# Rotary cross-attention and quantised feed-forward block, pipelined over 16 batches

A Trainium2 kernel in raw Bass, and a series of changes to it. Each change is traced through the code, then its result is given.

The kernel takes 16 batches through seven stages, `S_NORM` to `S_FFN`, as a software pipeline: at step `s` a stage works on batch `s - stage`, and most buffers have two slots chosen by `st.ring`. The scalar engine (ACT) and the vector engine (DVE) each run a body of eight turns `g` per step, beside GpSimd, the sync engine's DMAs and the tensor engine. Apart from the one-time preparation, nearly every dependency, also between two instructions of one engine, is a semaphore that grows by a fixed amount per batch: `st.wait(eng, sem, stage, per, k)` waits for `per * (s - stage) + k`. The tensor engine puts sixteen kinds of result, `XT` to `YY`, into three shared PSUM banks, and `claim` waits until the previous piece in the same bank has been read. `PIECE_BANK` gives the bank of each piece.

## The inputs

The reference program's inputs, by name, type and shape:

~~~text
x: float32 [16, 128, 256]
ctx_1024: float32 [16, 128, 128]
fside_BxSx2_0: float32 [16, 128, 2]
L0_xattn_Wq: float32 [256, 256]
L0_xattn_Wkv: float32 [128, 512]
L0_xattn_Wout: float32 [256, 256]
L0_xattn_bout: float32 [256]
L0_ffn_W1: float32 [1024, 256]
L0_ffn_b1: float32 [1024]
L0_ffn_W2: float32 [256, 1024]
L0_ffn_b2: float32 [256]
L0_ffn_s_act1: float32 [1]
L0_ffn_s_act2: float32 [1]
~~~

## The kernel

This version passes the check below. Parts that the changes do not touch are left out, as marked.

~~~python
import numpy as np
import concourse.bass as bass
from concourse import mybir
from contextlib import ExitStack
F32 = mybir.dt.float32
F32R = mybir.dt.float32r
BF16 = mybir.dt.bfloat16
I16 = mybir.dt.int16
I32 = mybir.dt.int32
ALU = mybir.AluOpType
ACT = mybir.ActivationFunctionType
AX = mybir.AxisListType
BATCH, TOK, DIM, CTX, HEADS, FFN = 16, 128, 256, 128, 32, 1024
HD = DIM // HEADS
GROUPS = HEADS // 4
DC = DIM // 128
FC = FFN // 128
EPS = 1e-5
SCALE = 1.0 / float(np.sqrt(np.float32(HD)))
QMIN, QMAX, HMAX = -8.0, 7.0, 15.0
ROPE_FREQ = float(np.float32(10000.0) ** np.float32(-0.5))
TWO_PI_HI = 6.28125
TWO_PI_MID = float(np.float32(2 * np.pi - 6.28125) - np.float32(2 * np.pi - 6.28125) % np.float32(2.0 ** -21))
TWO_PI_LO = float(2 * np.pi - 6.28125 - TWO_PI_MID)
SIN_LIMIT = 3.1415925
S_NORM, S_PROJ, S_STACK, S_MAX, S_ATT, S_OUT, S_FFN = range(7)
STEPS = BATCH + S_FFN
LOOP_FROM, LOOP_TO = S_FFN + 2, BATCH
XT, SQ0, MX1, QK, SQ1, XQ, AT1, H0, SK0, MX0, AT2, VV, H1, SK1, WO, YY = range(16)
PIECES = 16
PIECE_BANK = (1, 2, 0, 1, 2, 0, 1, 0, 2, 1, 0, 2, 1, 2, 0, 0)
EXPO = 4
WEIGHT_SLOTS = [2 * GROUPS + 6, 2 * GROUPS + 7, 3 * GROUPS + 1, 3 * GROUPS + 2]
LAG = 2
LOADS = ((0, 1), (1, 2), (2, 4), (4, 8), (8, 16))
NEG_ROW = 96 + 3 * HD
VREG = 3
class Step:
    def __init__(self, it, s, looped, held=None):
        self.it, self.s, self.looped = it, s, looped
        self.held = {} if held is None else held
    def value(self, per_turn, at):
        return self.held.get((per_turn, at), per_turn * self.it + at)
    def hold(self, eng, stage, per, k):
        if self.looped:
            key = (2 * per, per * (self.s - stage) + k)
            if key not in self.held:
                reg = eng.alloc_register()
                eng.reg_add(reg, key[0] * self.it, key[1])
                self.held[key] = eng.snap(reg)
    def has(self, stage):
        return self.looped or 0 <= self.s - stage < BATCH
    def ring(self, stage):
        return (self.s - stage) % 2
    def batch(self, stage):
        return self.value(2, self.s - stage) if self.looped else self.s - stage
    def wait(self, eng, sem, stage, per, k):
        at = per * (self.s - stage) + k
        if self.looped:
            assert at > 0
            eng.wait_ge(sem, self.value(2 * per, at))
        elif at > 0:
            eng.wait_ge(sem, at)
    def wait_dma(self, eng, sems, stage, per, back=0):
# ... lines 65 to 69 left out
        elif at > 0:
            eng.wait_ge(sem, at)
def run_steps(eng, body, hold=None):
    for s in range(LOOP_FROM):
        body(Step(0, s, False))
# ... lines 75 to 84 left out
def bcast(ap, axis, n):
    ap = ap.unsqueeze(axis)
    shape = list(ap.shape)
    shape[axis] = n
    return ap.broadcast_to(shape)
def xattn_ffn_kernel(nc, x, ctx_in, pos, wq_d, wkv_d, wout_d, bout_d, w1_d, b1_d, w2_d, b2_d, s1_d, s2_d, out_d):
    stack = ExitStack()
    with stack:
        def sb(name, shape, dt=F32):
            return stack.enter_context(nc.sbuf_tensor(name, shape, dt))
        def sem(name):
            return stack.enter_context(nc.semaphore(name))
        def sems(name, n=2):
            return [sem(f"{name}{i}") for i in range(n)]
# ... lines 99 to 184 left out
        def bank(name):
            return stack.enter_context(nc.psum_tensor(name, [128, 512], F32))
# ... lines 187 to 265 left out
        def copy_wT(eng, n):
            src = ps_exp[n % 2][:, 0:256].bitcast(BF16).rearrange("p (f c) -> p f c", f=4)
            which, c, quarter = n // 4, n // 2 % 2, n % 2
            fs = slice(4 * quarter, 4 * quarter + 4)
            dst = w1T[:, c, fs, :] if which == 0 else w2T[:, fs, 128 * c:128 * c + 128]
            eng.wait_ge(wT_in_psum, n + 1)
            copy = eng.tensor_copy if eng is nc.vector else eng.copy
            copy(dst, src).then_inc(wT_ready[n % 2], 1)
        def copy_queries(eng, st, half):
            r = st.ring(S_STACK)
            st.wait(eng, q_in_psum, S_STACK, 2, half + 1)
            st.wait_dma(eng, diag_placed[half], S_STACK, 64, back=1)
            copy = eng.tensor_copy if eng is nc.vector else eng.copy
            copy(q_comp[:, r, 4 * half:4 * half + 4, :],
                 ps_misc[PIECE_BANK[(SQ0, SQ1)[half]]][:, :].rearrange("p (g t) -> p g t", g=4)).then_inc(q_ready[half], 1)
        w_flat = [w1[:, :, :].rearrange("p c d -> p (c d)"), w2[:, :, :].rearrange("p c f -> p (c f)")]
        out_pairs = out_d.rearrange("(k two) t d -> k t two d", two=2)
        def norm_early(st):
            return not st.looped and st.s < 4
        def wait_loaded(eng, st, stage):
            if not st.looped:
                b = st.s - stage
                for n, (lo, hi) in enumerate(LOADS):
                    if lo == b or (st.s == LOOP_FROM - 1 and lo > b):
                        eng.wait_ge(loaded[n], 16)
        def all_rows(ap):
            return bcast(ap, 0, 128)
        @block.sync
        def _(sp):
            def load(n):
                lo, hi = LOADS[n]
                sp.dma_start(x_all[:, lo:hi, :], x[lo:hi].rearrange("b t d -> t b d")).then_inc(loaded[n], 16)
            def load_context(st):
                r, b = st.ring(S_NORM), st.batch(S_NORM)
                st.wait(sp, xT_in_psum, S_NORM, 1, -1)
                sp.dma_start(c_in[:, r, :], ctx_in[b]).then_inc(c_loaded[r], 16)
            def place_queries(st, half):
                r = st.ring(S_STACK)
                gs = slice(4 * half, 4 * half + 4)
                st.wait(sp, q_ready[half], S_STACK, 1, 1)
                st.wait(sp, exp_scores, S_STACK, GROUPS, 4 * half + 4 - 2 * GROUPS)
                if not st.looped and half == 0 and st.s < S_STACK + 2:
                    sp.wait_ge(zeros_ready, r + 1)
# ... lines 309 to 312 left out
            def place_maxima(st, half, stage):
                r = st.ring(stage)
                st.wait(sp, mxT_ready, stage, 2, half + 1)
                dst = q_diag[NEG_ROW:NEG_ROW + 1, r, 4 * half:4 * half + 4, :].rearrange("o g (j t) -> o (g j) t", j=4)
                sp.dma_start(dst.bitcast(F32), mxT[:, r, half, :].bitcast(F32)).then_inc(neg_placed[half][r], 16)
            def store(st):
                st.wait(sp, y_ready, S_FFN, 1, 1)
                pair = st.value(1, (st.s - S_FFN) // 2)
                sp.dma_start(out_pairs[pair], y[:, :, :]).then_inc(stored, 16)
# ... lines 322 to 356 left out
            def hold(st):
                for half in range(2):
                    st.hold(sp, S_STACK, GROUPS, 4 * half + 4 - 2 * GROUPS)
            run_steps(sp, body, hold)
            sp.wait_ge(stored, 16 * BATCH // 2)
        LATE = 16 * 6
        EARLY = 16 * 3
        POS = sem("pos_loaded")
        @block.gpsimd
        def _(pool):
# ... lines 367 to 377 left out
            def split_weight(n, lo, full, hi):
                pool.wait_ge(w_hi_ready, n + 1)
                pool.tensor_tensor(lo, full, hi, ALU.subtract).then_inc(w_lo_ready, 1)
            def clear_diagonal(r):
                pool.memset(q_diag[:, r, :, :].bitcast(I32), 0).then_inc(zeros_ready, 1)
            def fill_strips():
                pool.memset(v_strip[:, :, :, :], 0.0).then_inc(strips_ready, 1)
                pool.wait_ge(strips_ready, 1)
                for s in range(VREG):
                    for g in range(s, GROUPS, VREG):
                        ins = pool.memset(v_strip[:, :, 4 * g:4 * g + 4, 9 * s + HD:9 * s + HD + 1], 1.0)
                ins.then_inc(strips_ready, 1)
            def norm(st):
                r = st.ring(S_NORM)
                st.wait(pool, var1_ready, S_NORM, 1, 1)
                st.wait(pool, xn_ready, S_NORM, 1, -1)
                pool.tensor_tensor(rstd1[:, r, :], var1[:, r, :], minus_half[:, :], ALU.pow).then_inc(rstd1_ready, 1)
            def rotate(st):
                r = st.ring(S_PROJ)
                st.wait(pool, rope_terms, S_PROJ, 3, 3)
                st.wait(pool, hi_ready, S_PROJ, 2, -2)
                st.wait(pool, lo_ready, S_PROJ, 2, -2)
                pool.tensor_tensor(rot[:, r, :], by_cos[:, :], by_sin[:, :], ALU.add).then_inc(rot_ready, 1)
            def split_low(st, n):
                r = st.ring(S_PROJ)
                rows, at = (q_rows, k_rows)[n], (16, 8)[n]
                st.wait(pool, hi_ready, S_PROJ, 2, n + 1)
                src = rot[:, r, n * DIM:(n + 1) * DIM].rearrange("p (h d) -> p h d", d=HD)
                pool.tensor_tensor(rows[:, r, :, at:at + HD], src, rows[:, r, :, 0:HD], ALU.subtract)\
                    .then_inc(lo_ready, 1)
# ... lines 408 to 422 left out
            def residual_bias(st):
                r = st.ring(S_ATT)
                wait_loaded(pool, st, S_ATT)
                if not st.looped and st.s == S_ATT:
                    pool.wait_ge(late_loaded, LATE)
                st.wait(pool, x2_ready, S_ATT, 1, -1)
                pool.tensor_tensor(x_b[:, r, :], x_all[:, st.batch(S_ATT), :], bout[:, :], ALU.add).then_inc(x_b_ready, 1)
            def norm2(st):
                r = st.ring(S_OUT)
                st.wait(pool, var2_ready, S_OUT, 1, 1)
                st.wait(pool, xq_ready, S_OUT, 1, -1)
                pool.tensor_tensor(rstd2[:, r, :], var2[:, r, :], minus_half[:, :], ALU.pow).then_inc(rstd2_ready, 1)
            def output_bias(st):
                r = st.ring(S_OUT)
                st.wait(pool, x2_ready, S_OUT, 1, 1)
                st.wait(pool, y_ready, S_OUT, 1, -1)
                pool.tensor_tensor(x2_b[:, r, :], x2[:, r, :], b2q[:, :], ALU.add).then_inc(x2_b_ready, 1)
            def body(st):
                if not st.looped and st.s == S_OUT:
# ... lines 442 to 473 left out
        def _(act):
# ... lines 475 to 477 left out
            act.wait_ge(early_loaded, EARLY)
            act.copy(wq_hi[:, :, :], wq[:, :, :]).then_inc(w_hi_ready, 1)
            act.copy(wkv_hi[:, :], wkv[:, :]).then_inc(w_hi_ready, 1)
            def copy_xT(st):
                r = st.ring(S_PROJ)
                st.wait(act, xT_in_psum, S_PROJ, 1, 1)
                st.wait(act, v_in_psum, S_PROJ, 1, -1)
                act.copy(xT_hi[:, r, :], ps_misc[PIECE_BANK[XT]][:, 0:DIM + CTX]).then_inc(xT_hi_ready, 1)
            def split_high(st, n):
# ... lines 487 to 492 left out
                rows = (q_rows, k_rows)[n][:, r, :, :].bitcast(F32R).rearrange("p h (c d) -> p h c d", d=HD)
                act.copy(rows[:, :, 0:2, :] if n == 0 else rows[:, :, 0:3:2, :], src).then_inc(hi_ready, 1)
            def copy_v(st):
                r = st.ring(S_PROJ)
                st.wait(act, v_in_psum, S_PROJ, 1, 1)
                st.wait(act, v_ready, S_PROJ, 1, -1)
                act.copy(v_comp[:, r, :], ps_misc[PIECE_BANK[VV]][:, 0:DIM]).then_inc(v_copied, 1)
            def copy_keys(st, half):
                r = st.ring(S_STACK)
                st.wait(act, k_in_psum, S_STACK, 2, half + 1)
                st.wait(act, exp_scores, S_STACK, GROUPS, 4 * half + 4 - 2 * GROUPS)
                act.copy(k_stack[:, r, 4 * half:4 * half + 4, :],
                         ps_misc[PIECE_BANK[(SK0, SK1)[half]]][:, :].rearrange("p (g t) -> p g t", g=4)).then_inc(k_ready, 1)
            def exponentials(st, g):
                st.wait(act, exp_scores, S_ATT, GROUPS, g + 1)
                st.wait(act, av_done, S_ATT, GROUPS, g + 1 - EXPO)
                act.activation(expo[:, g % EXPO, :], ps_exp[g % 2][:, :], ACT.Exp, scale=SCALE).then_inc(exp_done, 1)
            def copy_av(st):
                r = st.ring(S_OUT)
                st.wait(act, av_done, S_OUT, GROUPS, GROUPS)
                st.wait(act, attn_in_psum, S_OUT, 1, -1)
                act.copy(av[:, r, :], ps_av[:, 0:384]).then_inc(av_copied, 1)
            def copy_attnT(st):
                r = st.ring(S_OUT)
                st.wait(act, attnT_in_psum, S_OUT, 1, 1)
                st.wait(act, wo_in_psum, S_OUT, 1, -1)
                act.copy(attnT_hi[:, r, :], ps_misc[PIECE_BANK[AT2]][:, 0:DIM]).then_inc(attnT_hi_ready, 1)
            def copy_xqT(st):
                r = st.ring(S_FFN)
                st.wait(act, xqT_in_psum, S_FFN, 1, 1)
                st.wait(act, h_in_psum, S_FFN, 2, -2)
                act.copy(xqT[:, r, :], ps_misc[PIECE_BANK[XQ]][:, 0:DIM // 2].bitcast(BF16)).then_inc(xqT_ready, 1)
            def relu(st, half):
                r = st.ring(S_FFN)
                st.wait(act, h_in_psum, S_FFN, 2, half + 1)
                st.wait(act, hq_ready, S_FFN, 2, half - 3)
                if not st.looped and st.s == S_FFN and half == 0:
                    act.wait_ge(bias_ready, 2)
                for c in range(4):
                    f = 4 * half + c
                    ins = act.activation(h_i[:, r, f, :], ps_misc[PIECE_BANK[(H0, H1)[half]]][:, 128 * c:128 * c + 128],
                                         ACT.Relu, bias=b1q[:, f:f + 1], scale=relu_scale[:, :])
                ins.then_inc(relu_done, 1)
            def body(st):
                for g in range(GROUPS):
# ... lines 538 to 543 left out
                    if st.has(S_ATT):
                        exponentials(st, g)
                    if g == 0 and st.has(S_STACK):
                        copy_queries(act, st, 0)
                    if g == 0 and not st.looped and st.s == S_PROJ:
                        act.wait_ge(ang_ready, 1)
                        act.activation(trig[:, :, :], red[:, 3, :, :], ACT.Sin).then_inc(trig_ready, 1)
                    if g == 3 and not st.looped and st.s == 3:
                        act.wait_ge(late_loaded, LATE)
                        act.copy(wout_hi[:, :, :], wout[:, :, :]).then_inc(w_hi_ready, 1)
                    before = st.s * GROUPS + g - 1
                    if not st.looped and before in WEIGHT_SLOTS:
                        copy_wT(act, 2 * WEIGHT_SLOTS.index(before) + 1)
                    if g == 2 and st.has(S_FFN):
                        copy_xqT(st)
                    if g == 3 and st.has(S_FFN):
                        relu(st, 0)
                    if g == 4 and st.has(S_STACK):
                        copy_keys(st, 0)
                    if g == 4 and st.has(S_PROJ):
                        split_high(st, 0)
                    if g == 5 and st.has(S_PROJ):
                        copy_v(st)
                    if g == 5 and st.has(S_FFN):
                        relu(st, 1)
                    if g == 6 and st.has(S_PROJ):
                        split_high(st, 1)
                    if g == 6 and st.has(S_STACK):
                        copy_keys(st, 1)
            run_steps(act, body)
        @block.vector
        def _(dve):
            steps = [0]
            def link(ins, chain):
                steps[0] += 1
                ins.then_inc(chain, 1)
                dve.wait_ge(chain, steps[0])
            def rope_tables():
                dve.wait_ge(POS, 16)
                for f, freq in enumerate((1.0, ROPE_FREQ)):
                    link(dve.tensor_scalar(ang[:, :, :, f], pos_sb[:, :, :], freq, None, ALU.mult), rope_step)
                angles = ang[:, :, :, :].rearrange("p b a f -> p (b a f)")
# ... lines 586 to 599 left out
            def spread_tables():
                dve.wait_ge(trig_ready, 1)
                sine = trig[:, 0, :].rearrange("p (b f) -> p b f", b=BATCH)
                cosine = trig[:, 1, :].rearrange("p (b f) -> p b f", b=BATCH)
                dve.tensor_copy(cos8[:, :, :, 0], cosine)
                dve.tensor_copy(cos8[:, :, :, 1], cosine)
                dve.tensor_scalar(sin_neg[:, :, :], sine, -1.0, None, ALU.mult)
                link(dve.tensor_copy(sin_pos[:, :, :], sine), rope_step)
            def weight_maxima(n):
                dve.wait_ge(w_loaded, 32)
                dve.tensor_reduce(out=wmax[:, n:n + 1], in_=w_flat[n], axis=AX.X, op=ALU.max,
                                  apply_absolute_value=True).then_inc(wmax_ready, 1)
            def prepare_levels():
                steps[0] = 0
                dve.wait_ge(wmax_shared, 1)
                link(dve.reciprocal(r_wmax[:, :], wmax_all[:, :]), wprep)
                link(dve.tensor_scalar(w_levels[:, :], r_wmax[:, :], QMAX, None, ALU.mult), wprep)
            def quantise_weights(n):
                link(dve.tensor_scalar(w_i[n][:, :], w_flat[n], w_levels[:, n:n + 1], None, ALU.mult), wprep)
                dve.tensor_scalar(w_q[n][:, :], w_i[n][:, :], QMIN, QMAX, ALU.max, ALU.min).then_inc(wq_ready, 1)
            def prepare_scales():
                dve.wait_ge(late_loaded, LATE)
                link(dve.reciprocal(r_act[:, :], s_act[:, :]), wprep)
                link(dve.tensor_scalar(w_scale[:, :], wmax_all[:, :], 1.0 / QMAX, None, ALU.mult), wprep)
                link(dve.tensor_tensor(h_scale[:, :], w_scale[:, :], s_act[:, :], ALU.mult), wprep)
                link(dve.reciprocal(r_h_scale[:, :], h_scale[:, :]), wprep)
                link(dve.tensor_tensor(relu_scale[:, :], h_scale[:, 0:1], r_act[:, 1:2], ALU.mult), wprep)
            def round_b2():
                link(dve.tensor_scalar(b2i[:, :], b2[:, :], r_h_scale[:, 1:2], None, ALU.mult), wprep)
                dve.tensor_scalar(b2q[:, :], b2i[:, :], h_scale[:, 1:2], None, ALU.mult).then_inc(bias_ready, 1)
            def round_b1():
                link(dve.tensor_scalar(b1i[:, :], b1[:, :], r_h_scale[:, 0:1], None, ALU.mult), wprep)
                dve.tensor_scalar(b1q[:, :], b1i[:, :], relu_scale[:, :], None, ALU.mult).then_inc(bias_ready, 1)
            def norm1_stats(st):
                r = st.ring(S_NORM)
                wait_loaded(dve, st, S_NORM)
                dve.bn_stats(bn1[:, r, :], x_all[:, st.batch(S_NORM), :]).then_inc(ln1_step, 1)
            def norm1_moments(st):
                r = st.ring(S_NORM)
                dve.bn_aggr(mv1[:, r, :], bn1[:, r, :]).then_inc(ln1_step, 1)
                st.wait(dve, ln1_step, S_NORM, 2, 2)
                st.wait(dve, rstd1_ready, S_NORM, 1, -1)
                dve.tensor_scalar(var1[:, r, :], mv1[:, r, 1:2], EPS, None, ALU.add).then_inc(var1_ready, 1)
            def norm1(st):
                r = st.ring(S_NORM)
                st.wait(dve, rstd1_ready, S_NORM, 1, 1)
                st.wait(dve, xT_in_psum, S_NORM, 1, -1)
                dve.tensor_scalar(xn[:, r, :], x_all[:, st.batch(S_NORM), :], mv1[:, r, 0:1], rstd1[:, r, :],
                                  ALU.subtract, ALU.mult).then_inc(xn_ready, 1)
            def split_xT(st):
                r = st.ring(S_PROJ)
                st.wait(dve, xT_hi_ready, S_PROJ, 1, 1)
                st.wait(dve, v_in_psum, S_PROJ, 1, -1)
                dve.tensor_tensor(xT_lo[:, r, :], ps_misc[PIECE_BANK[XT]][:, 0:DIM + CTX],
                                  xT_hi[:, r, :].bitcast(F32), ALU.subtract).then_inc(xT_lo_ready, 1)
            def split_attnT(st):
                r = st.ring(S_OUT)
                st.wait(dve, attnT_hi_ready, S_OUT, 1, 1)
                st.wait(dve, wo_in_psum, S_OUT, 1, -1)
                dve.tensor_tensor(attnT_lo[:, r, :], ps_misc[PIECE_BANK[AT2]][:, 0:DIM],
                                  attnT_hi[:, r, :].bitcast(F32), ALU.subtract).then_inc(attnT_lo_ready, 1)
            def rope(st):
                r, b = st.ring(S_PROJ), st.batch(S_PROJ)
                st.wait(dve, qk_in_psum, S_PROJ, 1, 1)
                st.wait(dve, rot_ready, S_PROJ, 1, 0)
                ps = ps_misc[PIECE_BANK[QK]][:, :]
                cos_b = bcast(cos8[:, b, :, :].rearrange("p f c -> p (f c)"), 1, 2 * HEADS)
                dve.tensor_tensor(by_cos[:, :].rearrange("p (h d) -> p h d", d=HD),
                                  ps.rearrange("p (h d) -> p h d", d=HD), cos_b, ALU.mult).then_inc(rope_terms, 1)
                pairs_in = ps.rearrange("p (h f c) -> p h f c", f=4, c=2)
                pairs_out = by_sin[:, :].rearrange("p (h f c) -> p h f c", f=4, c=2)
                for c, s in enumerate((sin_neg, sin_pos)):
                    dve.tensor_tensor(pairs_out[:, :, :, c], pairs_in[:, :, :, 1 - c],
                                      bcast(s[:, b, :], 1, 2 * HEADS), ALU.mult).then_inc(rope_terms, 1)
            def maxima(st, g):
                r = st.ring(S_MAX)
                st.wait(dve, max_scores, S_MAX, GROUPS, g + 1)
                if g == 0:
                    st.wait(dve, mx_in_psum, S_MAX, 2, -2)
                dve.tensor_reduce(out=mx[:, r, 4 * g:4 * g + 4],
                                  in_=ps_max[g % 2][:, :].rearrange("p (h k) -> p h k", h=4),
                                  axis=AX.X, op=ALU.max).then_inc(max_done, 1)
            def copy_maxima(st, half, stage):
                r = st.ring(stage)
                st.wait(dve, mx_in_psum, stage, 2, half + 1)
                st.wait_dma(dve, neg_placed[half], stage, 16, back=1)
                dve.tensor_copy(mxT[:, r, half, :], ps_misc[PIECE_BANK[(MX0, MX1)[half]]][0:16, 0:128]).then_inc(mxT_ready, 1)
            def normalise(st):
                r = st.ring(S_OUT)
                st.wait(dve, attn_in_psum, S_OUT, 1, 1)
                st.wait(dve, attn_ready, S_OUT, 1, -1)
                st.wait(dve, attnT_in_psum, S_OUT, 1, -1)
                sums = ps_misc[PIECE_BANK[AT1]][:, 0:384].rearrange("p (r i c) -> p r i c", r=3, i=4)\
                    [:, :, :, HD::9]
                inverse = r_sum[:, r, :].rearrange("p (r s i) -> p r i s", r=3, s=VREG)
                ins = dve.reciprocal(inverse, sums)
                ins.then_inc(r_sum_ready, 1)
                st.wait(dve, r_sum_ready, S_OUT, 1, 1)
                for region in range(3):
                    n = min(VREG, GROUPS - VREG * region)
                    cols = ps_misc[PIECE_BANK[AT1]][:, 128 * region:128 * region + 128].rearrange("p (i c) -> p i c", i=4)
                    vals = cols[:, :, 0:9 * n].rearrange("p i (s d) -> p s i d", d=9)[:, :, :, 0:HD]
                    h = 4 * VREG * region
                    scale = bcast(r_sum[:, r, h:h + 4 * n].rearrange("p (s i) -> p s i", s=n), 3, HD)
                    dst = attn[:, r, h * HD:(h + 4 * n) * HD].rearrange("p (s i d) -> p s i d", s=n, d=HD)
                    ins = dve.tensor_tensor(dst, vals, scale, ALU.mult)
                ins.then_inc(attn_ready, 1)
            def residual(st):
                r = st.ring(S_OUT)
                st.wait(dve, wo_in_psum, S_OUT, 1, 1)
                st.wait(dve, x_b_ready, S_OUT, 1, 1)
                st.wait(dve, x2_b_ready, S_OUT, 1, -1)
                dve.tensor_tensor(x2[:, r, :], ps_misc[PIECE_BANK[WO]][:, 0:DIM], x_b[:, r, :], ALU.add).then_inc(x2_ready, 1)
                st.wait(dve, x2_ready, S_OUT, 1, 1)
                dve.bn_stats(bn2[:, r, :], x2[:, r, :]).then_inc(ln2_step, 1)
            def norm2_moments(st):
                r = st.ring(S_OUT)
                dve.bn_aggr(mv2[:, r, :], bn2[:, r, :]).then_inc(ln2_step, 1)
                st.wait(dve, ln2_step, S_OUT, 2, 2)
                st.wait(dve, rstd2_ready, S_OUT, 1, -1)
                dve.tensor_scalar(var2[:, r, :], mv2[:, r, 1:2], EPS, None, ALU.add).then_inc(var2_ready, 1)
            def quantise_x(st):
                r = st.ring(S_FFN)
                st.wait(dve, rstd2_ready, S_FFN, 1, 1)
                dve.tensor_scalar(xn2[:, r, :], x2[:, r, :], mv2[:, r, 0:1], rstd2[:, r, :],
                                  ALU.subtract, ALU.mult).then_inc(xq_step, 1)
                st.wait(dve, xq_step, S_FFN, 2, 1)
                dve.tensor_scalar(xq_i[:, r, :], xn2[:, r, :], r_act[:, 0:1], None, ALU.mult).then_inc(xq_step, 1)
                st.wait(dve, xq_step, S_FFN, 2, 2)
                st.wait(dve, xqT_in_psum, S_FFN, 1, -1)
                dve.tensor_scalar(xq[:, r, :], xq_i[:, r, :], QMIN, QMAX, ALU.max, ALU.min).then_inc(xq_ready, 1)
            def clip_h(st, half):
                r = st.ring(S_FFN)
                fs = slice(4 * half, 4 * half + 4)
                st.wait(dve, relu_done, S_FFN, 2, half + 1)
                st.wait(dve, y_in_psum, S_FFN, 1, -1)
                dve.tensor_scalar(hq[:, r, fs, :], h_i[:, r, fs, :], 0.0, HMAX, ALU.max, ALU.min).then_inc(hq_ready, 1)
            def output(st):
                r = st.ring(S_FFN)
                st.wait(dve, y_in_psum, S_FFN, 1, 1)
                st.wait(dve, x2_b_ready, S_FFN, 1, 1)
                st.wait_dma(dve, [stored, stored], S_FFN, 16, back=1)
                dve.scalar_tensor_tensor(out=y[:, r, :], in0=ps_misc[PIECE_BANK[YY]][:, 0:DIM], scalar=h_scale[:, 1:2],
                                         in1=x2_b[:, r, :], op0=ALU.mult, op1=ALU.add).then_inc(y_ready, 1)
            def while_filling(st, g):
                at = (st.s, g)
                if at == (0, 2):
                    rope_tables()
                elif at == (1, 3):
                    weight_maxima(0)
                elif at == (1, 4):
                    weight_maxima(1)
                elif at == (2, 1):
                    prepare_levels()
                elif at in ((2, 3), (2, 4)):
                    quantise_weights(g - 3)
                elif at == (4, 0):
                    prepare_scales()
                before = st.s * GROUPS + g - 1
                if before in WEIGHT_SLOTS:
                    copy_wT(dve, 2 * WEIGHT_SLOTS.index(before))
                if at == (4, 3):
                    round_b1()
                elif at == (4, 5):
                    round_b2()
            def body(st):
                for g in range(GROUPS):
                    norm_at = 0 if norm_early(st) else 4
                    if g == norm_at + 1 and st.has(S_NORM):
                        st.wait(dve, ln1_step, S_NORM, 2, 1)
                    if g == 7 and st.has(S_OUT):
                        st.wait(dve, ln2_step, S_OUT, 2, 1)
                    if st.has(S_MAX):
                        maxima(st, g)
                    if g == 0 and st.has(S_PROJ):
                        split_xT(st)
                    if g == 0 and st.has(S_FFN):
                        quantise_x(st)
                    if g == norm_at and st.has(S_NORM):
                        norm1_stats(st)
                    if g == norm_at + 1 and st.has(S_NORM):
                        norm1_moments(st)
                    if g == 1 and st.has(S_ATT):
                        copy_maxima(st, 1, S_ATT)
                    if g == 1 and not st.looped and st.s == S_PROJ:
                        spread_tables()
                    if g == 1 and st.has(S_PROJ):
                        rope(st)
                    if g == 5 and st.has(S_OUT):
                        split_attnT(st)
                    if g == norm_at + 2 and st.has(S_NORM):
                        norm1(st)
                    if not st.looped:
                        while_filling(st, g)
                    if g == 2 and st.has(S_STACK):
                        copy_queries(dve, st, 1)
                    if g == 3 and st.has(S_OUT):
                        normalise(st)
                    if g == 4 and st.has(S_MAX):
                        copy_maxima(st, 0, S_MAX)
                    if g == 4 and st.has(S_FFN):
                        clip_h(st, 0)
                    if g == 6 and st.has(S_FFN):
                        clip_h(st, 1)
                    if g == 6 and st.has(S_OUT):
                        residual(st)
                    if g == 7 and st.has(S_OUT):
                        norm2_moments(st)
                    if g == 7 and st.has(S_FFN):
                        output(st)
            run_steps(dve, body)
        @block.tensor
        def _(pe):
            def mm(out, lhsT, rhs, start=True, stop=True, **kw):
                return pe.matmul(out, lhsT, rhs, start=start, stop=stop, skip_group_check=True, **kw)
            def transpose(out, in_, idn):
                return mm(out, in_, idn, is_transpose=True)
            emptied = {
                XT: (xT_lo_ready, S_PROJ, 1, 1), SQ0: (q_ready[0], S_STACK, 1, 1), MX1: (mxT_ready, S_ATT, 2, 2),
                QK: (rope_terms, S_PROJ, 3, 3), AT1: (attn_ready, S_OUT, 1, 1), XQ: (xqT_ready, S_FFN, 1, 1),
                SQ1: (q_ready[1], S_STACK, 1, 1), H0: (relu_done, S_FFN, 2, 1), AT2: (attnT_lo_ready, S_OUT, 1, 1),
                H1: (relu_done, S_FFN, 2, 2), WO: (x2_ready, S_OUT, 1, 1), MX0: (mxT_ready, S_MAX, 2, 1),
                VV: (v_copied, S_PROJ, 1, 1), SK0: (k_ready, S_STACK, 2, 1), YY: (y_ready, S_FFN, 1, 1),
                SK1: (k_ready, S_STACK, 2, 2),
            }
            def claim(st, piece):
                bank_n = PIECE_BANK[piece]
                for back in range(1, 2 * PIECES):
                    p = (piece - back) % PIECES
                    prev = Step(st.it, st.s + (piece - back) // PIECES, st.looped, st.held)
                    s_, stage, per, k = emptied[p]
                    if PIECE_BANK[p] == bank_n and prev.has(stage):
                        prev.wait(pe, s_, stage, per, k)
                        break
                return ps_misc[bank_n]
            def transpose_x(st):
                ps, r = claim(st, XT), st.ring(S_PROJ)
                st.wait(pe, xn_ready, S_PROJ, 1, 1)
                st.wait_dma(pe, c_loaded, S_PROJ, 16)
                for c in range(DC):
                    transpose(ps[:, 128 * c:128 * c + 128], xn[:, r, 128 * c:128 * c + 128], ident[:, :])
                transpose(ps[:, DIM:DIM + CTX], c_in[:, r, :], ident[:, :]).then_inc(xT_in_psum, 1)
            def split_product(st, out, terms, lo_ready_sem, stage):
                passes = [(x_hi, w) for x_hi, _, w_hi, w_lo in terms for w in (w_hi, w_lo)]
                passes += [(x_lo, w_hi) for _, x_lo, w_hi, _ in terms]
                for n, (x_part, w_part) in enumerate(passes):
                    if n == 2 * len(terms):
                        st.wait(pe, lo_ready_sem, stage, 1, 1)
                    ins = mm(out, x_part, w_part, n == 0, n == len(passes) - 1)
                return ins
            def x_terms(r, c, w_hi, w_lo):
                cols = slice(128 * c, 128 * c + 128)
                return xT_hi[:, r, cols], xT_lo[:, r, cols], w_hi, w_lo
            def project_qk(st):
                ps, r = claim(st, QK), st.ring(S_PROJ)
                if not st.looped and st.s == S_PROJ:
                    pe.wait_ge(w_lo_ready, 2)
                st.wait(pe, xT_hi_ready, S_PROJ, 1, 1)
                keys = [x_terms(r, DC, wkv_hi[:, 0:DIM], wkv_lo[:, 0:DIM])]
                queries = [x_terms(r, c, wq_hi[:, c, :], wq_lo[:, c, :]) for c in range(DC)]
                split_product(st, ps[:, 0:DIM], queries, xT_lo_ready, S_PROJ)
                split_product(st, ps[:, DIM:2 * DIM], keys, xT_lo_ready, S_PROJ).then_inc(qk_in_psum, 1)
            def project_v(st):
                ps, r = claim(st, VV), st.ring(S_PROJ)
                values = [x_terms(r, DC, wkv_hi[:, DIM:2 * DIM], wkv_lo[:, DIM:2 * DIM])]
                split_product(st, ps[:, 0:DIM], values, xT_lo_ready, S_PROJ).then_inc(v_in_psum, 1)
            def transpose_rows(st, piece, rows, in_psum, ready, half):
                ps, r = claim(st, piece), st.ring(S_STACK)
                st.wait(pe, lo_ready, S_STACK, 2, ready)
                for g in range(4):
                    h = 4 * (4 * half + g)
                    ins = transpose(ps[:, 128 * g:128 * g + 128], rows[:, r, h:h + 4, :].rearrange("p h c -> p (h c)"),
                                    ident[:, :])
                ins.then_inc(in_psum, 1)
            def scores_for_max(st, g):
                r = st.ring(S_MAX)
                if g % 4 == 0:
                    st.wait_dma(pe, diag_placed[g // 4], S_MAX, 64)
                    st.wait(pe, k_ready, S_MAX, 2, g // 4 + 1)
                st.wait(pe, max_done, S_MAX, GROUPS, g - 1)
                keys = k_stack[:, r, g, :].bitcast(BF16).rearrange("p (t w) -> p t w", w=2)[:, :, 1]
                queries = q_diag[:, r, g, :].bitcast(BF16).rearrange("p (t w) -> p t w", w=2)[:, :, 1]
                for i in range(4):
                    rows = slice(0, 96 if i < 3 else 128)
                    ins = mm(ps_max[g % 2][:, 128 * i:128 * i + 128], queries[rows, 128 * i:128 * i + 128], keys[rows])
                ins.then_inc(max_scores, 1)
            def transpose_maxima(st, half, stage, piece):
                ps, r = claim(st, piece), st.ring(stage)
                st.wait(pe, max_done, stage, GROUPS, 4 * half + 4)
                transpose(ps[0:16, 0:128], mx[:, r, 16 * half:16 * half + 16], ident[:, :]).then_inc(mx_in_psum, 1)
            def scores_for_exp(st, g):
                r = st.ring(S_ATT)
                if g % 4 == 0:
                    st.wait_dma(pe, neg_placed[g // 4], S_ATT, 16)
                st.wait(pe, exp_done, S_ATT, GROUPS, g - 1)
                mm(ps_exp[g % 2][:, :], k_stack[:, r, g, :], q_diag[:, r, g, :]).then_inc(exp_scores, 1)
            def weigh_values(st, g, stage):
                r = st.ring(stage)
# ... lines 898 to 903 left out
                for i in range(4):
                    ins = mm(ps[32 * i:32 * i + 32, :], v_strip[:, r, 4 * g + i, :], expo[:, g % EXPO, 128 * i:128 * i + 128],
                             g % VREG == 0, g % VREG == VREG - 1 or g == GROUPS - 1)
                ins.then_inc(av_done, 1)
            def transpose_av(st):
                ps, r = claim(st, AT1), st.ring(S_OUT)
                st.wait(pe, av_copied, S_OUT, 1, 1)
                for c in range(3):
                    ins = transpose(ps[:, 128 * c:128 * c + 128], av[:, r, 128 * c:128 * c + 128], ident[:, :])
                ins.then_inc(attn_in_psum, 1)
            def transpose_attn(st):
                ps, r = claim(st, AT2), st.ring(S_OUT)
                st.wait(pe, attn_ready, S_OUT, 1, 1)
                for c in range(DC):
                    ins = transpose(ps[:, 128 * c:128 * c + 128], attn[:, r, 128 * c:128 * c + 128], ident[:, :])
                ins.then_inc(attnT_in_psum, 1)
            def project_out(st):
                ps, r = claim(st, WO), st.ring(S_OUT)
                if not st.looped and st.s == S_OUT:
                    pe.wait_ge(w_lo_ready, 3)
                st.wait(pe, attnT_hi_ready, S_OUT, 1, 1)
                terms = [(attnT_hi[:, r, 128 * c:128 * c + 128], attnT_lo[:, r, 128 * c:128 * c + 128],
                          wout_hi[:, c, :], wout_lo[:, c, :]) for c in range(DC)]
                split_product(st, ps[:, 0:DIM], terms, attnT_lo_ready, S_OUT).then_inc(wo_in_psum, 1)
            def transpose_xq(st):
                ps, r = claim(st, XQ), st.ring(S_FFN)
                st.wait(pe, xq_ready, S_FFN, 1, 1)
                for c in range(DC):
                    ins = transpose(ps[:, 64 * c:64 * c + 64].bitcast(BF16), xq[:, r, 128 * c:128 * c + 128],
                                    ident_bf[:, :])
                ins.then_inc(xqT_in_psum, 1)
            def hidden(st, half, piece):
                ps, r = claim(st, piece), st.ring(S_FFN)
                st.wait(pe, xqT_ready, S_FFN, 1, 1)
                for f in range(4):
                    for c in range(DC):
                        ins = mm(ps[:, 128 * f:128 * f + 128], w1T[:, c, 4 * half + f, :],
                                 xqT[:, r, 128 * c:128 * c + 128], c == 0, c == DC - 1)
                ins.then_inc(h_in_psum, 1)
            def project_y(st):
                ps, r = claim(st, YY), st.ring(S_FFN)
                st.wait(pe, hq_ready, S_FFN, 2, 2)
                for f in range(FC):
                    ins = mm(ps[:, 0:DIM], hq[:, r, f, :], w2T[:, f, :], f == 0, f == FC - 1)
                ins.then_inc(y_in_psum, 1)
            def transpose_weights(n):
                which, c, quarter = n // 4, n // 2 % 2, n % 2
                pe.wait_ge(wq_ready, which + 1)
                if n >= 2:
                    pe.wait_ge(wT_ready[n % 2], n // 2)
                ps = ps_exp[n % 2][:, 0:256].bitcast(BF16)
                for f in range(4):
                    fc = 4 * quarter + f
                    at = fc * DIM + 128 * c if which == 0 else c * FFN + 128 * fc
                    ins = transpose(ps[:, 128 * f:128 * f + 128], w_q[which][:, at:at + 128], ident_bf[:, :])
                ins.then_inc(wT_in_psum, 1)
# ... lines 960 to 1013 left out
_INS = ['x', 'ctx_1024', 'fside_BxSx2_0', 'L0_xattn_Wq', 'L0_xattn_Wkv', 'L0_xattn_Wout', 'L0_xattn_bout',
        'L0_ffn_W1', 'L0_ffn_b1', 'L0_ffn_W2', 'L0_ffn_b2', 'L0_ffn_s_act1', 'L0_ffn_s_act2']
def kernel(**inputs):
# ... lines 1017 to 1022 left out
    for name in _INS:
        a = _np.ascontiguousarray(inputs[name])
        arrays[f"in_{name}_dram"] = a
        args.append(nc.dram_tensor(f"in_{name}_dram", a.shape, _mybir.dt.from_np(a.dtype), kind="ExternalInput").ap())
    args.append(nc.dram_tensor("out_dram", (BATCH, TOK, DIM), _mybir.dt.float32, kind="ExternalOutput").ap())
# ... lines 1028 to 1031 left out
~~~

## The check

Each version is built for the chip and then run in the instruction-level simulator with its race detector on. The run must end, and the outputs must be finite and agree with the reference within bounds. A version can fail by a data race (a PSUM bank conflict among them), a semaphore race, a deadlock, NaN or inf, wrong values, a read of memory that it has not written, or a refusal by the build. The simulator fills memory that was never written with NaN and refuses most reads of bytes that still belong to an earlier tile.

## Change 1, to the kernel above

~~~diff
--- before.py
+++ after.py
@@ -556,6 +556,8 @@
                         copy_wT(act, 2 * WEIGHT_SLOTS.index(before) + 1)
                     if g == 2 and st.has(S_FFN):
                         copy_xqT(st)
+                    if g == 2 and st.has(S_STACK):
+                        copy_queries(act, st, 1)
                     if g == 3 and st.has(S_FFN):
                         relu(st, 0)
                     if g == 4 and st.has(S_STACK):
~~~

The change adds a call `copy_queries(act, st, 1)` at `g == 2` on the scalar engine, and leaves the vector engine's `copy_queries(dve, st, 1)` as it stands. Two things are to be checked: whether `q_ready[1]` rises per step by the amount that `place_queries` and `claim` count on, and whether all accesses to the second half of `q_comp` and to the `SQ1` bank are ordered.

`copy_queries` ends in `.then_inc(q_ready[half], 1)`. With one call on ACT and one on DVE, `q_ready[1]` rises by 2 per batch. `place_queries` waits with `st.wait(sp, q_ready[half], S_STACK, 1, 1)`, and `emptied` holds `SQ1: (q_ready[1], S_STACK, 1, 1)`. Both count 1 per batch, so a single copy releases them.

Bank 2 holds `SQ0`, `SQ1`, `SK0`, `VV` and `SK1`. At step 2, `claim` for `SK0` needs `q_ready[1]` at 1, which ACT's copy supplies. `claim` for `VV` needs `k_ready` at 1, from ACT's `copy_keys`, and then `project_v` writes bank 2. DVE's copy sits behind `rope`, `prepare_levels` and `norm1`, and its wait on `q_in_psum` at 2 covers the tensor engine's work only up to the `SQ1` transposes.

Nothing orders DVE's read of bank 2 against `project_v`, and the Trainium skill's PSUM page allows no two engines in one bank and quadrant at once. The two copies are also unordered against each other, in the bank and in `q_comp`; in the bank the late copy can meet `SK0`'s transposes as well as `project_v`.

Verdict: it fails with a data race.

Result: the version failed with a data race.

~~~text
PsumBankConflict: PSUM bank conflict (core 0): DVE READ(ps_misc2) and the earlier PE WRITE(ps_misc2) both use PSUM bank 7, partitions 0-31, and nothing orders them: the earlier instruction is PE instruction #42 and engine DVE is only synchronized with PE instructions through #35. Two engines may not access one 2048-byte PSUM bank within the same 32-partition quadrant at the same time, reads included and whether or not their bytes overlap (here partitions 0-127 on PE and 0-127 on DVE): the bank is one single-ported RAM per partition and the hardware does not arbitrate. On trn2 the NEFF runs to completion and NRT reports TRAINIUM_NC_ERROR_TYPE_PSUM_COLLISION (NRT_EXEC_COMPLETED_WITH_ERR, code 1004), a colliding read can return corrupted data and a colliding Activation or DVE write is mostly dropped; measured for every pairing of a PE write, an Activation read or write and a DVE read or write in one block, clean across quadrants and across banks. Order the two with a semaphore wait, or put them on different banks. (neuron-cc's scheduler fences such pairs, in a pass concourse does not run; Tile serializes the accesses to each PSUM bank.)
[cut]
~~~

## Change 2, to the kernel above

~~~diff
--- before.py
+++ after.py
@@ -556,6 +556,8 @@
                         copy_wT(act, 2 * WEIGHT_SLOTS.index(before) + 1)
                     if g == 2 and st.has(S_FFN):
                         copy_xqT(st)
+                    if g == 2 and st.has(S_STACK):
+                        copy_queries(act, st, 1)
                     if g == 3 and st.has(S_FFN):
                         relu(st, 0)
                     if g == 4 and st.has(S_STACK):
@@ -637,6 +639,8 @@
             def norm1_moments(st):
                 r = st.ring(S_NORM)
                 dve.bn_aggr(mv1[:, r, :], bn1[:, r, :]).then_inc(ln1_step, 1)
+            def norm1_variance(st):
+                r = st.ring(S_NORM)
                 st.wait(dve, ln1_step, S_NORM, 2, 2)
                 st.wait(dve, rstd1_ready, S_NORM, 1, -1)
                 dve.tensor_scalar(var1[:, r, :], mv1[:, r, 1:2], EPS, None, ALU.add).then_inc(var1_ready, 1)
@@ -710,6 +714,8 @@
                 st.wait(dve, x_b_ready, S_OUT, 1, 1)
                 st.wait(dve, x2_b_ready, S_OUT, 1, -1)
                 dve.tensor_tensor(x2[:, r, :], ps_misc[PIECE_BANK[WO]][:, 0:DIM], x_b[:, r, :], ALU.add).then_inc(x2_ready, 1)
+            def norm2_stats(st):
+                r = st.ring(S_OUT)
                 st.wait(dve, x2_ready, S_OUT, 1, 1)
                 dve.bn_stats(bn2[:, r, :], x2[:, r, :]).then_inc(ln2_step, 1)
             def norm2_moments(st):
@@ -718,16 +724,19 @@
                 st.wait(dve, ln2_step, S_OUT, 2, 2)
                 st.wait(dve, rstd2_ready, S_OUT, 1, -1)
                 dve.tensor_scalar(var2[:, r, :], mv2[:, r, 1:2], EPS, None, ALU.add).then_inc(var2_ready, 1)
-            def quantise_x(st):
+            def quantise_x(st, part):
                 r = st.ring(S_FFN)
-                st.wait(dve, rstd2_ready, S_FFN, 1, 1)
-                dve.tensor_scalar(xn2[:, r, :], x2[:, r, :], mv2[:, r, 0:1], rstd2[:, r, :],
-                                  ALU.subtract, ALU.mult).then_inc(xq_step, 1)
-                st.wait(dve, xq_step, S_FFN, 2, 1)
-                dve.tensor_scalar(xq_i[:, r, :], xn2[:, r, :], r_act[:, 0:1], None, ALU.mult).then_inc(xq_step, 1)
-                st.wait(dve, xq_step, S_FFN, 2, 2)
-                st.wait(dve, xqT_in_psum, S_FFN, 1, -1)
-                dve.tensor_scalar(xq[:, r, :], xq_i[:, r, :], QMIN, QMAX, ALU.max, ALU.min).then_inc(xq_ready, 1)
+                if part == 0:
+                    st.wait(dve, rstd2_ready, S_FFN, 1, 1)
+                    dve.tensor_scalar(xn2[:, r, :], x2[:, r, :], mv2[:, r, 0:1], rstd2[:, r, :],
+                                      ALU.subtract, ALU.mult).then_inc(xq_step, 1)
+                elif part == 1:
+                    st.wait(dve, xq_step, S_FFN, 2, 1)
+                    dve.tensor_scalar(xq_i[:, r, :], xn2[:, r, :], r_act[:, 0:1], None, ALU.mult).then_inc(xq_step, 1)
+                else:
+                    st.wait(dve, xq_step, S_FFN, 2, 2)
+                    st.wait(dve, xqT_in_psum, S_FFN, 1, -1)
+                    dve.tensor_scalar(xq[:, r, :], xq_i[:, r, :], QMIN, QMAX, ALU.max, ALU.min).then_inc(xq_ready, 1)
             def clip_h(st, half):
                 r = st.ring(S_FFN)
                 fs = slice(4 * half, 4 * half + 4)
@@ -771,38 +780,45 @@
                         st.wait(dve, ln2_step, S_OUT, 2, 1)
                     if st.has(S_MAX):
                         maxima(st, g)
+                    if g == 0 and st.has(S_FFN):
+                        quantise_x(st, 0)
                     if g == 0 and st.has(S_PROJ):
                         split_xT(st)
                     if g == 0 and st.has(S_FFN):
-                        quantise_x(st)
+                        quantise_x(st, 0)
+                        quantise_x(st, 1)
                     if g == norm_at and st.has(S_NORM):
                         norm1_stats(st)
                     if g == norm_at + 1 and st.has(S_NORM):
                         norm1_moments(st)
                     if g == 1 and st.has(S_ATT):
                         copy_maxima(st, 1, S_ATT)
+                    if g == 1 and st.has(S_FFN):
+                        quantise_x(st, 2)
                     if g == 1 and not st.looped and st.s == S_PROJ:
                         spread_tables()
+                    if g == 5 and st.has(S_OUT):
+                        split_attnT(st)
+                    if g == norm_at + 1 and st.has(S_NORM):
+                        norm1_variance(st)
                     if g == 1 and st.has(S_PROJ):
                         rope(st)
-                    if g == 5 and st.has(S_OUT):
-                        split_attnT(st)
+                    if g == 6 and st.has(S_FFN):
+                        clip_h(st, 1)
+                    if g == 6 and st.has(S_OUT):
+                        residual(st)
                     if g == norm_at + 2 and st.has(S_NORM):
                         norm1(st)
+                    if g == 6 and st.has(S_OUT):
+                        norm2_stats(st)
                     if not st.looped:
                         while_filling(st, g)
-                    if g == 2 and st.has(S_STACK):
-                        copy_queries(dve, st, 1)
                     if g == 3 and st.has(S_OUT):
                         normalise(st)
                     if g == 4 and st.has(S_MAX):
                         copy_maxima(st, 0, S_MAX)
                     if g == 4 and st.has(S_FFN):
                         clip_h(st, 0)
-                    if g == 6 and st.has(S_FFN):
-                        clip_h(st, 1)
-                    if g == 6 and st.has(S_OUT):
-                        residual(st)
                     if g == 7 and st.has(S_OUT):
                         norm2_moments(st)
                     if g == 7 and st.has(S_FFN):
@@ -942,8 +958,9 @@
                 ins.then_inc(h_in_psum, 1)
             def project_y(st):
                 ps, r = claim(st, YY), st.ring(S_FFN)
-                st.wait(pe, hq_ready, S_FFN, 2, 2)
                 for f in range(FC):
+                    if f % 4 == 0:
+                        st.wait(pe, hq_ready, S_FFN, 2, f // 4 + 1)
                     ins = mm(ps[:, 0:DIM], hq[:, r, f, :], w2T[:, f, :], f == 0, f == FC - 1)
                 ins.then_inc(y_in_psum, 1)
             def transpose_weights(n):
~~~

The change moves the second `copy_queries` to the scalar engine, splits and reorders the norm, residual and `quantise_x` work on the vector engine, and makes `project_y` wait per half of `hq`. Two things are to be checked: whether each `hq_ready` wait covers the `hq` slices read after it, and whether `xq_step` rises by the two per step that the waits in `quantise_x` assume.

`clip_h(st, 0)` at `g == 4` writes `hq` slices 0 to 3, and `clip_h(st, 1)` at `g == 6` writes slices 4 to 7. Each adds 1 to `hq_ready`, in DVE's queue order. For FFN batch n, `project_y` waits for 2n + 1 before `f` = 0 and for 2n + 2 before `f` = 4, so each group reads slices already written.

`quantise_x(st, 0)` adds 1 to `xq_step`, and the body calls it at `g == 0` both before and after `split_xT`. Part 1 adds another, so the rise is 3 per step where the waits count 2.

At step 6, the first with `S_FFN`, both calls write `xn2[:, 0, :]`. Between them stands `split_xT`, which waits on `xT_hi_ready` and `v_in_psum`; the second call waits on `rstd2_ready` at 1, already met. No wait counts the first write, so the two writes of `xn2` are unordered. They store equal values, but the extra count does harm later in the queue: part 2's wait for 2 is met by the two part 0 calls, without part 1's `xq_i`.

Verdict: it fails with a data race.

Result: the version failed with a data race.

~~~text
RaceCondition: Single-core race (core 0)
WRITE(xn2) without proper synchronization with prior op WRITE(xn2) which is DVE instruction #126, but this WRITE is only synchronized with DVE instructions through #124.
Prior Instruction I-1734 : DVE TensorScalarPtr wait:S[rstd2_ready]>=1 out=[dt.float32@xn2_set:[[512, 128], [1, 256]]] in=[dt.float32@x2_set:[[512, 128], [1, 256]], dt.float32@mv2_set:[[4, 128], [1, 1]], dt.float32@rstd2_set:[[2, 128], [1, 1]]] op0=AluOpType.subtract reverse0=False op1=AluOpType.mult reverse1=False apply_transpose=False is_tensor_scalar_addr=False is_scalar_tensor_tensor=False is_tensor_tensor_scan=False negate_second_output=False  update:S[xq_step]++1
[cut]
~~~

## Change 3, to the kernel above

~~~diff
--- before.py
+++ after.py
@@ -556,6 +556,8 @@
                         copy_wT(act, 2 * WEIGHT_SLOTS.index(before) + 1)
                     if g == 2 and st.has(S_FFN):
                         copy_xqT(st)
+                    if g == 2 and st.has(S_STACK):
+                        copy_queries(act, st, 1)
                     if g == 3 and st.has(S_FFN):
                         relu(st, 0)
                     if g == 4 and st.has(S_STACK):
@@ -637,6 +639,8 @@
             def norm1_moments(st):
                 r = st.ring(S_NORM)
                 dve.bn_aggr(mv1[:, r, :], bn1[:, r, :]).then_inc(ln1_step, 1)
+            def norm1_variance(st):
+                r = st.ring(S_NORM)
                 st.wait(dve, ln1_step, S_NORM, 2, 2)
                 st.wait(dve, rstd1_ready, S_NORM, 1, -1)
                 dve.tensor_scalar(var1[:, r, :], mv1[:, r, 1:2], EPS, None, ALU.add).then_inc(var1_ready, 1)
@@ -710,6 +714,8 @@
                 st.wait(dve, x_b_ready, S_OUT, 1, 1)
                 st.wait(dve, x2_b_ready, S_OUT, 1, -1)
                 dve.tensor_tensor(x2[:, r, :], ps_misc[PIECE_BANK[WO]][:, 0:DIM], x_b[:, r, :], ALU.add).then_inc(x2_ready, 1)
+            def norm2_stats(st):
+                r = st.ring(S_OUT)
                 st.wait(dve, x2_ready, S_OUT, 1, 1)
                 dve.bn_stats(bn2[:, r, :], x2[:, r, :]).then_inc(ln2_step, 1)
             def norm2_moments(st):
@@ -718,16 +724,19 @@
                 st.wait(dve, ln2_step, S_OUT, 2, 2)
                 st.wait(dve, rstd2_ready, S_OUT, 1, -1)
                 dve.tensor_scalar(var2[:, r, :], mv2[:, r, 1:2], EPS, None, ALU.add).then_inc(var2_ready, 1)
-            def quantise_x(st):
+            def quantise_x(st, part):
                 r = st.ring(S_FFN)
-                st.wait(dve, rstd2_ready, S_FFN, 1, 1)
-                dve.tensor_scalar(xn2[:, r, :], x2[:, r, :], mv2[:, r, 0:1], rstd2[:, r, :],
-                                  ALU.subtract, ALU.mult).then_inc(xq_step, 1)
-                st.wait(dve, xq_step, S_FFN, 2, 1)
-                dve.tensor_scalar(xq_i[:, r, :], xn2[:, r, :], r_act[:, 0:1], None, ALU.mult).then_inc(xq_step, 1)
-                st.wait(dve, xq_step, S_FFN, 2, 2)
-                st.wait(dve, xqT_in_psum, S_FFN, 1, -1)
-                dve.tensor_scalar(xq[:, r, :], xq_i[:, r, :], QMIN, QMAX, ALU.max, ALU.min).then_inc(xq_ready, 1)
+                if part == 0:
+                    st.wait(dve, rstd2_ready, S_FFN, 1, 1)
+                    dve.tensor_scalar(xn2[:, r, :], x2[:, r, :], mv2[:, r, 0:1], rstd2[:, r, :],
+                                      ALU.subtract, ALU.mult).then_inc(xq_step, 1)
+                elif part == 1:
+                    st.wait(dve, xq_step, S_FFN, 2, 1)
+                    dve.tensor_scalar(xq_i[:, r, :], xn2[:, r, :], r_act[:, 0:1], None, ALU.mult).then_inc(xq_step, 1)
+                else:
+                    st.wait(dve, xq_step, S_FFN, 2, 2)
+                    st.wait(dve, xqT_in_psum, S_FFN, 1, -1)
+                    dve.tensor_scalar(xq[:, r, :], xq_i[:, r, :], QMIN, QMAX, ALU.max, ALU.min).then_inc(xq_ready, 1)
             def clip_h(st, half):
                 r = st.ring(S_FFN)
                 fs = slice(4 * half, 4 * half + 4)
@@ -774,35 +783,40 @@
                     if g == 0 and st.has(S_PROJ):
                         split_xT(st)
                     if g == 0 and st.has(S_FFN):
-                        quantise_x(st)
+                        quantise_x(st, 0)
+                        quantise_x(st, 1)
                     if g == norm_at and st.has(S_NORM):
                         norm1_stats(st)
                     if g == norm_at + 1 and st.has(S_NORM):
                         norm1_moments(st)
                     if g == 1 and st.has(S_ATT):
                         copy_maxima(st, 1, S_ATT)
+                    if g == 1 and st.has(S_FFN):
+                        quantise_x(st, 2)
                     if g == 1 and not st.looped and st.s == S_PROJ:
                         spread_tables()
+                    if g == 5 and st.has(S_OUT):
+                        split_attnT(st)
+                    if g == norm_at + 1 and st.has(S_NORM):
+                        norm1_variance(st)
                     if g == 1 and st.has(S_PROJ):
                         rope(st)
-                    if g == 5 and st.has(S_OUT):
-                        split_attnT(st)
+                    if g == 6 and st.has(S_FFN):
+                        clip_h(st, 1)
+                    if g == 6 and st.has(S_OUT):
+                        residual(st)
                     if g == norm_at + 2 and st.has(S_NORM):
                         norm1(st)
+                    if g == 6 and st.has(S_OUT):
+                        norm2_stats(st)
                     if not st.looped:
                         while_filling(st, g)
-                    if g == 2 and st.has(S_STACK):
-                        copy_queries(dve, st, 1)
                     if g == 3 and st.has(S_OUT):
                         normalise(st)
                     if g == 4 and st.has(S_MAX):
                         copy_maxima(st, 0, S_MAX)
                     if g == 4 and st.has(S_FFN):
                         clip_h(st, 0)
-                    if g == 6 and st.has(S_FFN):
-                        clip_h(st, 1)
-                    if g == 6 and st.has(S_OUT):
-                        residual(st)
                     if g == 7 and st.has(S_OUT):
                         norm2_moments(st)
                     if g == 7 and st.has(S_FFN):
~~~

The change moves the second `copy_queries` to the scalar engine, splits the norm and `quantise_x` work into parts, and issues these parts, `clip_h(st, 1)` and `residual` at new points. Two things are to be checked: whether the new engine orders leave no cycle of waits through `copy_xqT` and `copy_queries`, and whether each part of `quantise_x` still waits for the `xq_step` count of the part it reads.

On ACT at `g == 2`, `copy_xqT` waits for `xqT_in_psum`, and `copy_queries(act, st, 1)` behind it waits for `q_in_psum` and for an older batch's `diag_placed[1]`. `claim` counts pieces in index order: `SQ0` 1, `MX1` 2, `SQ1` 4, `XQ` 5, `SK0` 8. `XQ` follows `MX1` in bank 0, so it needs `mxT_ready` from `copy_maxima(st, 1, S_ATT)` and `xq_ready` from part 2, both DVE work at `g == 1`. `SQ1` follows `SQ0` in bank 2 and needs `q_ready[0]`, which ACT gives at `g == 0`. `q_ready[1]` is needed by `SK0`, behind `XQ`. None of these ACT waits rests on a copy that ACT issues later, and `q_ready[1]` still rises by 1 per batch because the DVE call is gone.

For FFN batch n, part 0 raises `xq_step` to 2n + 1. Part 1 waits for 2n + 1 and raises it to 2n + 2. Part 2, at `g == 1`, waits for 2n + 2, and for `xqT_in_psum` at n - 1, the transpose of batch n - 2 from the same `xq` slot. Each part therefore reads finished data. `norm1_variance` and `norm2_stats` keep their waits on `ln1_step` and `x2_ready`. `clip_h(st, 1)` and `residual` now stand ahead of `norm1`, and neither needs it: the `xn` that it writes is first read by the next step's `XT`.

Verdict: it passes the check.

Result: the version passed the check.

## Change 4, on top of change 3

~~~diff
--- before.py
+++ after.py
@@ -956,8 +956,9 @@
                 ins.then_inc(h_in_psum, 1)
             def project_y(st):
                 ps, r = claim(st, YY), st.ring(S_FFN)
-                st.wait(pe, hq_ready, S_FFN, 2, 2)
                 for f in range(FC):
+                    if f % 4 == 0:
+                        st.wait(pe, hq_ready, S_FFN, 2, f // 4 + 1)
                     ins = mm(ps[:, 0:DIM], hq[:, r, f, :], w2T[:, f, :], f == 0, f == FC - 1)
                 ins.then_inc(y_in_psum, 1)
             def transpose_weights(n):
~~~

The change replaces the single wait on `hq_ready` at the head of `project_y` by one wait before each group of four matmuls. Two things are to be checked: whether the count `f // 4 + 1` on `hq_ready` is reached only after `clip_h` has written the four `hq` slices read next, and whether the accumulation in the `YY` bank stays undisturbed while the tensor engine waits between the groups.

`clip_h(st, 0)` at `g == 4` writes `hq[:, r, 0:4, :]`, and `clip_h(st, 1)` at `g == 6` writes `hq[:, r, 4:8, :]`. Each adds 1 to `hq_ready`, and the Trainium skill's PSUM page calls VectorE's queue strict FIFO. For FFN batch n the count stands at 2n beforehand, so 2n + 1 means slices 0 to 3 and 2n + 2 means slices 4 to 7. The new waits ask for exactly these before `f` = 0 and `f` = 4.

`YY` lies in bank 0. Its `claim` waits for `x2_ready`, given by `residual` behind `clip_h(st, 1)`, or at step 21, which has no `S_OUT` batch, for `relu_done` of `H0`. No other matmul stands between `f` = 3 and `f` = 4, and matmuls keep program order. `start` is set only at `f` = 0, so nothing clears the bank's bits meanwhile. `output` reads only after `y_in_psum`, and the next step's `MX1`, or its `XQ` once no `MX1` is left, waits for `y_ready`.

The second wait cannot close a circle: `clip_h(st, 1)` needs `relu_done` from `H1`, piece 12, ahead of `YY`, piece 15, and `y_in_psum` only at n - 1.

Verdict: it passes the check.

Result: the version passed the check.

## Change 5, on top of change 4

~~~diff
--- before.py
+++ after.py
@@ -817,6 +817,10 @@
                         copy_maxima(st, 0, S_MAX)
                     if g == 4 and st.has(S_FFN):
                         clip_h(st, 0)
+                    if g == 6 and st.has(S_FFN):
+                        clip_h(st, 1)
+                    if g == 6 and st.has(S_OUT):
+                        residual(st)
                     if g == 7 and st.has(S_OUT):
                         norm2_moments(st)
                     if g == 7 and st.has(S_FFN):
~~~

The change adds calls of `clip_h(st, 1)` and `residual(st)` at `g == 6` after `clip_h(st, 0)` in the vector engine's body, and keeps the earlier calls of both. Two things are to be checked: whether `x2_ready` and `hq_ready` rise per step by what their waiters count on, and whether the `WO` bank and `x_b` still hold this step's data at every read by `residual`.

Each `residual` adds 1 to `x2_ready` and each `clip_h` 1 to `hq_ready`, so a full step now adds 2 and 3. `WO: (x2_ready, S_OUT, 1, 1)` counts 1 and `project_y` counts 2. Step 5, the first with `S_OUT`, leaves `x2_ready` at 2, which is what `claim` for `YY` asks at step 6 before that step's `residual` has read `WO`.

The `x_b` slot is exposed too: `residual_bias` for batch 2 waits for `x2_ready` at 1, met by the first `residual` of batch 0. Both hazards involve work of step 6.

Step 5 already breaks inside DVE's queue at `g == 6`. The first `residual` writes `x2[:, 0, :]`, `norm1` runs, and `norm2_stats` reads that slot with `bn_stats`, adding 1 to `ln2_step`. The second `residual` then writes the slot again. Its waits are `wo_in_psum` at 1 and `x_b_ready` at 1, both met, and none on `x2_b_ready`, whose count would be -1. The wait on `ln2_step` stands only at `g == 7`. Nothing orders this write of `x2` after the `bn_stats` read.

Verdict: it fails with a data race.

Result: the version failed with a data race.

~~~text
RaceCondition: Single-core race (core 0)
WRITE(x2) without proper synchronization with prior op READ(x2) which is DVE instruction #121, but this WRITE is only synchronized with DVE instructions through #119.
Prior Instruction I-1723 : DVE BNStats wait:S[x2_ready]>=1 out=[dt.float32@bn2_set:[[12, 128], [1, 6]]] in=[dt.float32@x2_set:[[512, 128], [1, 256]]]  update:S[ln2_step]++1
Current Instruction I-1726 : DVE TensorTensor wait:S[x_b_ready]>=1 out=[dt.float32@x2_set:[[512, 128], [1, 256]]] in=[dt.float32@ps_misc0_set:[[512, 128], [1, 256]], dt.float32@x_b_set:[[512, 128], [1, 256]]] op=AluOpType.add  update:S[x2_ready]++1
~~~

## Change 6, on top of change 4

~~~diff
--- before.py
+++ after.py
@@ -780,10 +780,11 @@
                         st.wait(dve, ln2_step, S_OUT, 2, 1)
                     if st.has(S_MAX):
                         maxima(st, g)
+                    if g == 0 and st.has(S_FFN):
+                        quantise_x(st, 0)
                     if g == 0 and st.has(S_PROJ):
                         split_xT(st)
                     if g == 0 and st.has(S_FFN):
-                        quantise_x(st, 0)
                         quantise_x(st, 1)
                     if g == norm_at and st.has(S_NORM):
                         norm1_stats(st)
@@ -853,13 +854,15 @@
                 for c in range(DC):
                     transpose(ps[:, 128 * c:128 * c + 128], xn[:, r, 128 * c:128 * c + 128], ident[:, :])
                 transpose(ps[:, DIM:DIM + CTX], c_in[:, r, :], ident[:, :]).then_inc(xT_in_psum, 1)
-            def split_product(st, out, terms, lo_ready_sem, stage):
-                passes = [(x_hi, w) for x_hi, _, w_hi, w_lo in terms for w in (w_hi, w_lo)]
-                passes += [(x_lo, w_hi) for _, x_lo, w_hi, _ in terms]
-                for n, (x_part, w_part) in enumerate(passes):
-                    if n == 2 * len(terms):
-                        st.wait(pe, lo_ready_sem, stage, 1, 1)
-                    ins = mm(out, x_part, w_part, n == 0, n == len(passes) - 1)
+            def split_products(st, products, lo_ready_sem, stage):
+                for out, terms in products:
+                    high = [(x_hi, w) for x_hi, _, w_hi, w_lo in terms for w in (w_hi, w_lo)]
+                    for n, (x_part, w_part) in enumerate(high):
+                        mm(out, x_part, w_part, n == 0, False)
+                st.wait(pe, lo_ready_sem, stage, 1, 1)
+                for out, terms in products:
+                    for n, (_, x_lo, w_hi, _) in enumerate(terms):
+                        ins = mm(out, x_lo, w_hi, False, n == len(terms) - 1)
                 return ins
             def x_terms(r, c, w_hi, w_lo):
                 cols = slice(128 * c, 128 * c + 128)
@@ -869,14 +872,14 @@
                 if not st.looped and st.s == S_PROJ:
                     pe.wait_ge(w_lo_ready, 2)
                 st.wait(pe, xT_hi_ready, S_PROJ, 1, 1)
+                queries = [x_terms(r, c, wq_hi[:, c, :], wq_lo[:, c, :]) for c in range(DC)]
                 keys = [x_terms(r, DC, wkv_hi[:, 0:DIM], wkv_lo[:, 0:DIM])]
-                queries = [x_terms(r, c, wq_hi[:, c, :], wq_lo[:, c, :]) for c in range(DC)]
-                split_product(st, ps[:, 0:DIM], queries, xT_lo_ready, S_PROJ)
-                split_product(st, ps[:, DIM:2 * DIM], keys, xT_lo_ready, S_PROJ).then_inc(qk_in_psum, 1)
+                split_products(st, [(ps[:, 0:DIM], queries), (ps[:, DIM:2 * DIM], keys)], xT_lo_ready, S_PROJ)\
+                    .then_inc(qk_in_psum, 1)
             def project_v(st):
                 ps, r = claim(st, VV), st.ring(S_PROJ)
                 values = [x_terms(r, DC, wkv_hi[:, DIM:2 * DIM], wkv_lo[:, DIM:2 * DIM])]
-                split_product(st, ps[:, 0:DIM], values, xT_lo_ready, S_PROJ).then_inc(v_in_psum, 1)
+                split_products(st, [(ps[:, 0:DIM], values)], xT_lo_ready, S_PROJ).then_inc(v_in_psum, 1)
             def transpose_rows(st, piece, rows, in_psum, ready, half):
                 ps, r = claim(st, piece), st.ring(S_STACK)
                 st.wait(pe, lo_ready, S_STACK, 2, ready)
@@ -938,7 +941,7 @@
                 st.wait(pe, attnT_hi_ready, S_OUT, 1, 1)
                 terms = [(attnT_hi[:, r, 128 * c:128 * c + 128], attnT_lo[:, r, 128 * c:128 * c + 128],
                           wout_hi[:, c, :], wout_lo[:, c, :]) for c in range(DC)]
-                split_product(st, ps[:, 0:DIM], terms, attnT_lo_ready, S_OUT).then_inc(wo_in_psum, 1)
+                split_products(st, [(ps[:, 0:DIM], terms)], attnT_lo_ready, S_OUT).then_inc(wo_in_psum, 1)
             def transpose_xq(st):
                 ps, r = claim(st, XQ), st.ring(S_FFN)
                 st.wait(pe, xq_ready, S_FFN, 1, 1)
~~~

The change issues `quantise_x(st, 0)` before `split_xT`, and replaces `split_product` by `split_products`, which runs the high passes of all products before the low passes of any. Two things are to be checked: whether `rstd2_ready` can be reached without the `split_xT` now behind it, and whether the low passes into `ps[:, 0:DIM]` still add to its high sums after the keys' `start=True` matmul in the `QK` bank.

`quantise_x(st, 0)` waits for `rstd2_ready`, raised by GpSimd's `norm2` for `S_OUT` of the step before. That needs `var2_ready` from `norm2_moments` at `g == 7` of that step, and `xq_ready` of an older batch. None of this needs the present `split_xT`, and part 0 still runs once, so `xq_step` keeps its 2 per step.

The `QK` piece fills bank 1: queries in `ps[:, 0:DIM]`, keys in `ps[:, DIM:2 * DIM]`, together 512 fp32 or 2 KiB. `split_products` issues four high passes for the queries, then two for the keys, the first of these with `n == 0` as `start`. The Trainium skill's PSUM page states that such a matmul clears the `has_written` bits of the whole 2 KiB bank in the quadrants it writes, and that a later matmul without the flag overwrites where the bit is clear.

The queries' first low pass, with start `False`, therefore replaces their high sum, and the second adds to that. The queries keep only `x_lo` times `w_hi` over two chunks. The keys set their own bits and stay right. `rope` and the scores then work on queries that have lost their main part.

Verdict: it gives wrong values.

Result: the version gave wrong values.

~~~text
output 0 (16, 128, 256): relative error 1.877e-01 (under 2e-2 is asked for); farthest at (5, 120, 15): 1.585466980934143 for 0.32173585891723633
~~~
